# A change to a kernel

A Trainium2 kernel in Tile for eight cores. Each change is traced through the code before it is run; then its result is given, and at the end why.

## The inputs

From the reference program:

~~~python
kernel_name = 'mk_adj_resnorm_d1_adj_r2_447996'
_drawn_inputs = setup_float32
def setup_float32(seed: int=0):
    np.random.seed(seed)
    _w = jnp.asarray
    def _rec_inputs():
        import jax
        import jax.numpy as jnp
        _gk = jax.random.key(0)
        x = -0.0001538 + 1 * jax.random.normal(jax.random.fold_in(_gk, 1), (32, 256, 384), jnp.float32)
        _a = jax.random.bernoulli(jax.random.fold_in(_gk, 2), 0.03125, (32, 256, 256))
        _a = jnp.logical_or(_a, jnp.swapaxes(_a, -1, -2))
        _a = jnp.logical_or(_a, jnp.eye(256, dtype=bool))
        _af = _a.astype(jnp.float32)
        _af = _af * jax.random.uniform(jax.random.fold_in(_gk, 3), (32, 256, 256), jnp.float32, 0.05, 4.42607)
        adj = _af
        return (x, adj)
    x, adj = _rec_inputs()
    def _L0_gnn_setup():
        import jax, jax.numpy as jnp
        import numpy as np
        NUM_HEADS = 12
        HIDDEN = 384
        HEAD = HIDDEN // NUM_HEADS
        SCALE = HIDDEN ** (-0.5)
        key = jax.random.key(0)
        ks = jax.random.split(key, 8)
        B, N = (16, 256)
        std = HIDDEN ** (-0.5)
        return {'x': jax.random.normal(ks[0], (B, N, HIDDEN), dtype=jnp.float32), 'encoding_bias': jax.random.normal(ks[1], (B, N, N), dtype=jnp.float32), 'Wq': jax.random.normal(ks[2], (HIDDEN, HIDDEN), dtype=jnp.float32) * std, 'Wk': jax.random.normal(ks[3], (HIDDEN, HIDDEN), dtype=jnp.float32) * std, 'Wv': jax.random.normal(ks[4], (HIDDEN, HIDDEN), dtype=jnp.float32) * std, 'bv': jax.random.normal(ks[5], (HIDDEN,), dtype=jnp.float32) * 0.01, 'Wo': jax.random.normal(ks[6], (HIDDEN, HIDDEN), dtype=jnp.float32) * std, 'bo': jax.random.normal(ks[7], (HIDDEN,), dtype=jnp.float32) * 0.01}
    _L0_gnn_all = _L0_gnn_setup()
    _L0_gnn_in = {k: v for k, v in _L0_gnn_all.items() if k in ('Wq', 'Wk', 'Wv', 'bv', 'Wo', 'bo')}
    del _L0_gnn_all
    return {'x': x, 'adj': adj, 'L0_gnn_Wq': _L0_gnn_in['Wq'], 'L0_gnn_Wk': _L0_gnn_in['Wk'], 'L0_gnn_Wv': _L0_gnn_in['Wv'], 'L0_gnn_bv': _L0_gnn_in['bv'], 'L0_gnn_Wo': _L0_gnn_in['Wo'], 'L0_gnn_bo': _L0_gnn_in['bo']}
def setup_float32(seed=0):
    import zlib
    import numpy as np
    out = dict(_drawn_inputs(seed))
    spreads = {}
    factors = {'L0_gnn_bv': 5.199, 'L0_gnn_bo': 5.737}
    for name, (base, spread) in spreads.items():
        noise = np.random.default_rng([zlib.crc32(name.encode()), seed]).standard_normal(out[name].shape)
        drawn = base * np.exp(spread * noise) if base else spread * noise
        out[name] = jnp.asarray(drawn.astype(out[name].dtype))
    for name, factor in factors.items():
        out[name] = (out[name] * factor).astype(out[name].dtype)
    return out
def setup_inputs():
    return {k: jnp.asarray(v).astype(jnp.bfloat16) for k, v in setup_float32(0).items()}
~~~

## The kernel

This version passes the check below.

~~~python
import concourse.bass as bass
from concourse import mybir
from concourse.libnrt import (
    PhysicalAddress,
    get_dma_mask_from_physical,
    logical_to_physical_core_id,
)
from concourse.masks import make_identity
BF16 = mybir.dt.bfloat16
F32 = mybir.dt.float32
ALU = mybir.AluOpType
AF = mybir.ActivationFunctionType
ENG = mybir.EngineType
N_CORES = 8
B, N, H = 32, 256, 384
HEADS, HD = 12, 32
VW = HD + 2
ADJ_LIM, R_LO, R_HI = 30.0, 1e-30, 1e15
BPC = B // N_CORES
SCALE = H ** -0.5
EPS = 1e-5
def input_shard_spec():
    return {}
def bcast(ap, shape):
    return ap.broadcast_to(shape)
def kernel(tc, ins, outs):
    nc = tc.nc
    x, adj, out = ins["x"], ins["adj"], outs[0]
    w_in = {k: ins["L0_gnn_W" + k] for k in "qkvo"}
    with (
        tc.sbuf_pool(name="const", bufs=1) as const,
        tc.sbuf_pool(name="work", bufs=3) as work,
        tc.sbuf_pool(name="small", bufs=4) as small,
        tc.psum_pool(name="ps_s", bufs=1) as ps_s,
        tc.psum_pool(name="ps_o", bufs=1) as ps_o,
        tc.psum_pool(name="ps_m", bufs=2) as ps_m,
    ):
        ident = const.tile([128, 128], BF16, name="ident")
        make_identity(nc, ident[:])
        mhalf = const.tile([128, 2], F32, name="mhalf")
        nc.gpsimd.memset(mhalf[:], -0.5)
        xs = [const.tile([128, 2, H], BF16, name=f"xs{b}") for b in range(BPC)]
        xb = [const.tile([128, 2, H], BF16, name=f"xb{b}") for b in range(BPC)]
        adja = const.tile([128, BPC, 2, N], BF16, name="adja")
        adjs = [adja[:, b] for b in range(BPC)]
        recs = const.tile([128, BPC * 2, HEADS, 2], F32, name="recs")
        amax = const.tile([128, 1], F32, name="amax")
        amin = const.tile([128, 1], F32, name="amin")
        ajunk = const.tile([128, BPC * 2 * N], BF16, name="ajunk")
        okall = const.tile([128, N_CORES], F32, name="okall")
        okme = const.tile([128, 1], F32, name="okme")
        ones = const.tile([128, 1], F32, name="ones")
        nc.gpsimd.memset(okall[:], 1.0)
        nc.gpsimd.memset(ones[:], 1.0)
        wn = {(k, o): const.tile([128, H], BF16, name=f"w{k}{o}") for k in "qkvo" for o in range(3)}
        bvb = const.tile([128, H], BF16, name="bvb")
        bob = const.tile([128, H], BF16, name="bob")
        pid = {nc.sync: nc.sync.partition_id(), nc.scalar: nc.scalar.partition_id()}
        def load_w(eng, k, o):
            eng.dma_start(out=wn[k, o][:], in_=w_in[k][o * 128 : (o + 1) * 128, :])
        def load_x(eng, b):
            eng.dma_start(out=xs[b][:], in_=x[bass.ds(pid[eng] * BPC + b, 1)].rearrange("o (p t) h -> p (o t) h", t=2))
        def load_adj(eng, b):
            eng.dma_start(out=adjs[b], in_=adj[bass.ds(pid[eng] * BPC + b, 1)].rearrange("o (p t) m -> p (o t) m", t=2))
        load_w(nc.sync, "q", 0)
        load_x(nc.scalar, 0)
        load_w(nc.sync, "k", 0)
        load_adj(nc.scalar, 0)
        load_w(nc.sync, "v", 0)
        load_w(nc.scalar, "v", 1)
        load_w(nc.sync, "v", 2)
        nc.gpsimd.dma_start(out=bvb[:], in_=ins["L0_gnn_bv"][:].unsqueeze(0).broadcast_to([128, H]))
        load_w(nc.sync, "q", 1)
        load_w(nc.sync, "k", 1)
        load_w(nc.sync, "q", 2)
        load_w(nc.sync, "k", 2)
        load_x(nc.sync, 1)
        load_adj(nc.sync, 1)
        nc.gpsimd.dma_start(out=bob[:], in_=ins["L0_gnn_bo"][:].unsqueeze(0).broadcast_to([128, H]))
        for o in range(3):
            load_w(nc.sync, "o", o)
        for b in range(2, BPC):
            load_x(nc.sync, b)
            load_adj(nc.sync, b)
        v1 = [const.tile([128, 2, HEADS, VW], BF16, name=f"v1{b}") for b in range(BPC)]
        for b in range(BPC):
            nc.gpsimd.memset(v1[b][:, 0, :, HD:VW], 1.0)
            nc.gpsimd.memset(v1[b][:, 1, :, HD : HD + 1], 1.0)
            nc.gpsimd.memset(v1[b][:, 1, :, HD + 1 : VW], 0.0)
        xT = [const.tile([128, 3, N], BF16, name=f"xT{b}") for b in range(BPC)]
        wT = const.tile([128, 4, 3, H], BF16, name="wT")
        E = [const.tile([128, 2 * N], BF16, name=f"E{b}") for b in range(BPC)]
        qk = {(b, g): const.tile([128, 2, N], BF16, name=f"qk{b}{g}") for b in range(BPC) for g in range(3)}
        every = [const.tile([128, N_CORES, 2 * H], BF16, name=f"every{b}") for b in range(BPC)]
        wslot = {k: i for i, k in enumerate("qkvo")}
        def transpose_w(parts, copy):
            pt = ps_m.tile([128, len(parts), 3, 128], BF16, name="pm")
            for i, (k, o) in enumerate(parts):
                for ic in range(3):
                    nc.tensor.transpose(pt[:, i, ic, :], wn[k, o][:, ic * 128 : (ic + 1) * 128], ident[:])
            for i, (k, o) in enumerate(parts):
                copy(out=wT[:, wslot[k], :, o * 128 : (o + 1) * 128], in_=pt[:, i])
        def transpose_x(b):
            pt = ps_m.tile([128, 3, N], BF16, name="pm")
            for ic in range(3):
                for t in range(2):
                    nc.tensor.transpose(
                        pt[:, ic, t * 128 : (t + 1) * 128], xs[b][:, t, ic * 128 : (ic + 1) * 128], ident[:]
                    )
            nc.vector.tensor_copy(out=xT[b][:], in_=pt[:])
        def adj_exp(b):
            pt = ps_m.tile([128, 2, 2, 128], BF16, name="pm")
            for s in range(2):
                for t in range(2):
                    nc.tensor.transpose(
                        pt[:, s, t, :],
                        adjs[b][:, t, :].rearrange("p (m s) -> p s m", s=2)[:, s, :],
                        ident[:],
                    )
            nc.scalar.activation(out=E[b][:], in_=pt[:].rearrange("p a b c -> p (a b c)"), func=AF.Exp)
        def project_qk(b, g):
            pq = ps_m.tile([128, 2, N], F32, name="pm")
            for i in range(2):
                for ic in range(3):
                    nc.tensor.matmul(
                        pq[:, i, :],
                        lhsT=wT[:, i, ic, g * 128 : (g + 1) * 128],
                        rhs=xT[b][:, ic, :],
                        start=ic == 0,
                        stop=ic == 2,
                    )
            nc.scalar.copy(out=qk[b, g][:], in_=pq[:])
        def project_v(b, s):
            pv = ps_m.tile([128, H], F32, name="pm")
            for ic in range(3):
                nc.tensor.matmul(
                    pv[:],
                    lhsT=xT[b][:, ic, s * 128 : (s + 1) * 128],
                    rhs=wT[:, 2, ic, :],
                    start=ic == 0,
                    stop=ic == 2,
                )
            nc.vector.tensor_tensor(
                out=v1[b][:, s, :, 0:HD],
                in0=pv[:].rearrange("p (h d) -> p h d", d=HD),
                in1=bvb[:].rearrange("p (h d) -> p h d", d=HD),
                op=ALU.add,
            )
        def scores(b, g):
            ss = [ps_s.tile([128, 2, 2, N], F32, name=f"s_ps{hp}") for hp in range(2)]
            for s in range(2):
                for j in range(4):
                    r = slice(32 * j, 32 * j + 32)
                    nc.tensor.matmul(
                        ss[j // 2][:, j % 2, s, :],
                        lhsT=qk[b, g][r, 1, s * 128 : (s + 1) * 128],
                        rhs=qk[b, g][r, 0, :],
                        start=True,
                        stop=True,
                        tile_position=(32 * j, 0),
                    )
            pss = []
            for hp in range(2):
                p_sb = work.tile([128, 2, 2 * N], BF16, name="p_sb")
                nc.scalar.activation(
                    out=p_sb[:], in_=ss[hp][:].rearrange("p a b c -> p a (b c)"), func=AF.Exp, scale=SCALE
                )
                pss.append(p_sb)
            return pss
        def weigh(b, pss):
            pws = []
            for p_sb in pss:
                p_w = work.tile([128, 2, 2, N], BF16, name="p_w", bufs=4)
                nc.vector.tensor_tensor(
                    out=p_w[:].rearrange("p a b c -> p a (b c)"),
                    in0=p_sb[:],
                    in1=E[b][:].unsqueeze(1).broadcast_to([128, 2, 2 * N]),
                    op=ALU.mult,
                )
                pws.append(p_w)
            return pws
        def attend(b, g, pws, po):
            for j in range(4):
                h = g * 4 + j
                for t in range(2):
                    for s in range(2):
                        nc.tensor.matmul(
                            po[t][:, h, :],
                            lhsT=pws[j // 2][:, j % 2, s, t * 128 : (t + 1) * 128],
                            rhs=v1[b][:, s, h, :],
                            start=s == 0,
                            stop=s == 1,
                        )
        def normalize(b, po):
            on = work.tile([128, 2, H], BF16, name="on", bufs=2)
            for t in range(2):
                rec = recs[:, 2 * b + t]
                nc.vector.reciprocal(out=rec, in_=po[t][:, :, HD:VW])
                nc.vector.tensor_tensor(
                    out=on[:, t].rearrange("p (h d) -> p h d", d=HD),
                    in0=po[t][:, :, 0:HD],
                    in1=rec[:, :, 0:1].broadcast_to([128, HEADS, HD]),
                    op=ALU.mult,
                )
            return on
        def transpose_o(on):
            pt = ps_m.tile([128, 2, 3, 128], BF16, name="pm")
            oT = work.tile([128, 2, 3, 128], BF16, name="oT", bufs=2)
            for t in range(2):
                for c in range(3):
                    nc.tensor.transpose(pt[:, t, c, :], on[:, t, c * 128 : (c + 1) * 128], ident[:])
            nc.vector.tensor_copy(out=oT[:], in_=pt[:])
            return oT
        def output(b, t, oT, res):
            py = ps_m.tile([128, H], F32, name="pm")
            nc.tensor.matmul(py[:], lhsT=ident[:], rhs=xb[b][:, t, :], start=True, stop=False)
            for c in range(3):
                nc.tensor.matmul(py[:], lhsT=oT[:, t, c, :], rhs=wT[:, 3, c, :], start=False, stop=c == 2)
            layer_norm(py, res, t)
        def layer_norm(py, res, t):
            ysb = work.tile([128, H], F32, name="ysb", bufs=4)
            nc.scalar.copy(out=ysb[:], in_=py[:])
            st = small.tile([128, 6], F32, name="st")
            mv = small.tile([128, 2], F32, name="mv")
            nc.vector.bn_stats(out=st[:], in_=py[:])
            nc.vector.bn_aggr(out=mv[:], in_=st[:])
            veps = small.tile([128, 1], F32, name="veps")
            rstd = small.tile([128, 1], F32, name="rstd")
            nc.gpsimd.tensor_scalar(veps[:], mv[:, 1:2], EPS, None, ALU.add)
            nc.gpsimd.tensor_tensor(out=rstd[:], in0=veps[:], in1=mhalf[:, 0:1], op=ALU.pow)
            nc.gpsimd.tensor_scalar(res[:, t, :], ysb[:], mv[:, 0:1], rstd[:], ALU.subtract, ALU.mult)
        for b in range(BPC):
            nc.gpsimd.tensor_tensor(
                out=xb[b][:], in0=xs[b][:], in1=bob[:].unsqueeze(1).broadcast_to([128, 2, H]), op=ALU.add
            )
        ress = [const.tile([128, 2, H], BF16, name=f"res{b}") for b in range(BPC)]
        opened = []
        def exchange(cc, b):
            for arm in tc.SwitchCoreId([ENG.Pool, ENG.SP], n=128):
                rank = arm.logical % 8
                dst = logical_to_physical_core_id(arm.logical - rank, arm.node_id_4, trn_type="TRN2")
                if rank:
                    pa = PhysicalAddress.from_phys(dst)
                    cc.remote_dma(
                        every[b][:, rank, :],
                        ress[b][:].rearrange("p t h -> p (t h)"),
                        remote_sem=cc.sems[b],
                        pid=pa.pnc,
                        routing_id=pa.rid,
                        dma_engine_mask=get_dma_mask_from_physical(arm.pa.phys, dst),
                    )
                else:
                    cc.wait_entry_barrier(synchronizes=[every[b][:]])
                    inc = 0
                    for r in range(1, 8):
                        peer = logical_to_physical_core_id(arm.logical + r, arm.node_id_4, trn_type="TRN2")
                        inc += bin(get_dma_mask_from_physical(peer, dst)).count("1")
                    nc.sync.dma_start(out=out[b].rearrange("(p t) h -> p t h", t=2), in_=ress[b][:])
                    cc.wait_inc(cc.sems[b], inc, acquire=[every[b][:]])
                    nc.sync.dma_start(
                        out=out[:, :, :].rearrange("(r b) (p t) h -> p r b (t h)", b=BPC, t=2)[:, 1:, b, :],
                        in_=every[b][:, 1:, :],
                    )
        def check_adj():
            flat = adja[:].rearrange("p b t m -> p (b t m)")
            nc.vector.tensor_scalar(ajunk[:], flat, 1.0, 0.0, ALU.mult, ALU.max, accum_out=amax[:])
            nc.vector.tensor_scalar(ajunk[:], flat, 1.0, 0.0, ALU.mult, ALU.min, accum_out=amin[:])
        def check_rows():
            r, rh = (recs[:, :, :, i] for i in range(2))
            shape = [128, BPC * 2, HEADS]
            ge, ok, half, pad = (small.tile(shape, F32, name=n, bufs=1) for n in ("ge", "ok", "half", "pad"))
            okr = small.tile([128, 1], F32, name="okr", bufs=1)
            nc.vector.tensor_scalar(ge[:], r, R_LO, None, ALU.is_ge)
            nc.vector.scalar_tensor_tensor(ok[:], r, R_HI, ge[:], ALU.is_le, ALU.mult)
            nc.vector.tensor_scalar(half[:], rh, 1.0 / 128, None, ALU.is_equal)
            nc.vector.scalar_tensor_tensor(pad[:], r, 1.0 / 256, half[:], ALU.is_equal, ALU.mult)
            nc.vector.tensor_tensor(out=ok[:], in0=ok[:], in1=pad[:], op=ALU.subtract)
            nc.vector.tensor_reduce(out=okr[:], in_=ok[:], axis=mybir.AxisListType.XY, op=ALU.min)
            nc.vector.scalar_tensor_tensor(okr[:], amax[:], ADJ_LIM, okr[:], ALU.is_le, ALU.mult)
            nc.vector.scalar_tensor_tensor(okme[:], amin[:], -ADJ_LIM, okr[:], ALU.is_ge, ALU.mult)
        def exchange_ok(cc):
            for arm in tc.SwitchCoreId([ENG.Pool], n=128):
                rank = arm.logical % 8
                dst = logical_to_physical_core_id(arm.logical - rank, arm.node_id_4, trn_type="TRN2")
                if rank:
                    pa = PhysicalAddress.from_phys(dst)
                    cc.remote_dma(
                        okall[:, rank : rank + 1],
                        okme[:],
                        remote_sem=cc.sems[BPC],
                        pid=pa.pnc,
                        routing_id=pa.rid,
                        dma_engine_mask=get_dma_mask_from_physical(arm.pa.phys, dst),
                    )
                else:
                    inc = 0
                    for r in range(1, 8):
                        peer = logical_to_physical_core_id(arm.logical + r, arm.node_id_4, trn_type="TRN2")
                        inc += bin(get_dma_mask_from_physical(peer, dst)).count("1")
                    cc.wait_inc(cc.sems[BPC], inc, acquire=[okall[:]])
        def recompute(i):
            xi = work.tile([128, 2, H], BF16, name="f_x", bufs=1)
            ai = work.tile([128, 2, N], BF16, name="f_a", bufs=1)
            nc.sync.dma_start(out=xi[:], in_=x[bass.ds(i, 1)].rearrange("o (p t) h -> p (o t) h", t=2))
            nc.sync.dma_start(out=ai[:], in_=adj[bass.ds(i, 1)].rearrange("o (p t) m -> p (o t) m", t=2))
            xbi = work.tile([128, 2, H], BF16, name="f_xb", bufs=1)
            nc.gpsimd.tensor_tensor(
                out=xbi[:], in0=xi[:], in1=bob[:].unsqueeze(1).broadcast_to([128, 2, H]), op=ALU.add
            )
            xTi = work.tile([128, 3, N], BF16, name="f_xT", bufs=1)
            pt = ps_m.tile([128, 3, N], BF16, name="pm")
            for ic in range(3):
                for t in range(2):
                    nc.tensor.transpose(
                        pt[:, ic, t * 128 : (t + 1) * 128], xi[:, t, ic * 128 : (ic + 1) * 128], ident[:]
                    )
            nc.vector.tensor_copy(out=xTi[:], in_=pt[:])
            qki = work.tile([128, 3, 2, N], BF16, name="f_qk", bufs=1)
            for g in range(3):
                pq = ps_m.tile([128, 2, N], F32, name="pm")
                for w in range(2):
                    for ic in range(3):
                        nc.tensor.matmul(
                            pq[:, w, :],
                            lhsT=wT[:, w, ic, g * 128 : (g + 1) * 128],
                            rhs=xTi[:, ic, :],
                            start=ic == 0,
                            stop=ic == 2,
                        )
                nc.scalar.copy(out=qki[:, g], in_=pq[:])
            vi = work.tile([128, 2, H], BF16, name="f_v", bufs=1)
            for s in range(2):
                pv = ps_m.tile([128, H], F32, name="pm")
                for ic in range(3):
                    nc.tensor.matmul(
                        pv[:],
                        lhsT=xTi[:, ic, s * 128 : (s + 1) * 128],
                        rhs=wT[:, 2, ic, :],
                        start=ic == 0,
                        stop=ic == 2,
                    )
                nc.vector.tensor_tensor(out=vi[:, s], in0=pv[:], in1=bvb[:], op=ALU.add)
            resi = work.tile([128, 2, H], BF16, name="f_res", bufs=1)
            for t in range(2):
                on = work.tile([128, H], BF16, name="f_on", bufs=1)
                for g in range(3):
                    sp = ps_s.tile([128, 4, N], F32, name="s_ps0")
                    for j in range(4):
                        nc.tensor.matmul(
                            sp[:, j, :],
                            lhsT=qki[32 * j : 32 * j + 32, g, 0, t * 128 : (t + 1) * 128],
                            rhs=qki[32 * j : 32 * j + 32, g, 1, :],
                            start=True,
                            stop=True,
                            tile_position=(32 * j, 0),
                        )
                    a = work.tile([128, 4, N], F32, name="f_s", bufs=1)
                    mx, big, den, keep = (
                        small.tile([128, 4, 1], F32, name=n, bufs=1) for n in ("f_mx", "f_big", "f_den", "f_keep")
                    )
                    nc.vector.scalar_tensor_tensor(
                        a[:].rearrange("p j (m s) -> p j m s", s=2)[:, :, :, 0],
                        sp[:, :, 0:128],
                        SCALE,
                        ai[:, t, :].rearrange("p (m s) -> p s m", s=2)[:, 0:1, :].broadcast_to([128, 4, 128]),
                        ALU.mult,
                        ALU.add,
                    )
                    nc.vector.scalar_tensor_tensor(
                        a[:].rearrange("p j (m s) -> p j m s", s=2)[:, :, :, 1],
                        sp[:, :, 128:256],
                        SCALE,
                        ai[:, t, :].rearrange("p (m s) -> p s m", s=2)[:, 1:2, :].broadcast_to([128, 4, 128]),
                        ALU.mult,
                        ALU.add,
                    )
                    nc.vector.tensor_reduce(out=mx[:], in_=a[:], axis=mybir.AxisListType.X, op=ALU.max)
                    nc.vector.tensor_reduce(
                        out=big[:], in_=a[:], axis=mybir.AxisListType.X, op=ALU.max, apply_absolute_value=True
                    )
                    nc.vector.tensor_tensor(
                        out=a[:], in0=a[:], in1=mx[:].broadcast_to([128, 4, N]), op=ALU.subtract
                    )
                    nc.scalar.activation(out=a[:], in_=a[:], func=AF.Exp)
                    nc.vector.tensor_reduce(out=den[:], in_=a[:], axis=mybir.AxisListType.X, op=ALU.add)
                    nc.vector.tensor_scalar(keep[:], big[:], 0.0, None, ALU.not_equal)
                    nc.vector.reciprocal(out=den[:], in_=den[:])
                    nc.vector.tensor_tensor(out=den[:], in0=den[:], in1=keep[:], op=ALU.mult)
                    pn = work.tile([128, 4, N], BF16, name="f_p", bufs=1)
                    nc.vector.tensor_tensor(
                        out=pn[:], in0=a[:], in1=den[:].broadcast_to([128, 4, N]), op=ALU.mult
                    )
                    pp = ps_m.tile([128, 4, 2, 128], BF16, name="pm")
                    pT = work.tile([128, 4, 2, 128], BF16, name="f_pT", bufs=1)
                    for j in range(4):
                        for s in range(2):
                            nc.tensor.transpose(
                                pp[:, j, s, :], pn[:, j, :].rearrange("p (m s) -> p s m", s=2)[:, s, :], ident[:]
                            )
                    nc.vector.tensor_copy(out=pT[:], in_=pp[:])
                    oo = ps_o.tile([128, HEADS, VW], F32, name="po0")
                    for j in range(4):
                        h = 4 * g + j
                        for s in range(2):
                            nc.tensor.matmul(
                                oo[:, j, 0:HD],
                                lhsT=pT[:, j, s, :],
                                rhs=vi[:, s, h * HD : (h + 1) * HD],
                                start=s == 0,
                                stop=s == 1,
                            )
                    nc.vector.tensor_copy(
                        out=on[:, g * 128 : (g + 1) * 128].rearrange("p (j d) -> p j d", d=HD), in_=oo[:, 0:4, 0:HD]
                    )
                po = ps_m.tile([128, 3, 128], BF16, name="pm")
                oT = work.tile([128, 3, 128], BF16, name="f_oT", bufs=1)
                for c in range(3):
                    nc.tensor.transpose(po[:, c, :], on[:, c * 128 : (c + 1) * 128], ident[:])
                nc.vector.tensor_copy(out=oT[:], in_=po[:])
                py = ps_m.tile([128, H], F32, name="pm")
                nc.tensor.matmul(py[:], lhsT=ident[:], rhs=xbi[:, t, :], start=True, stop=False)
                for c in range(3):
                    nc.tensor.matmul(py[:], lhsT=oT[:, c, :], rhs=wT[:, 3, c, :], start=False, stop=c == 2)
                layer_norm(py, resi, t)
            nc.sync.dma_start(out=out[bass.ds(i, 1)].rearrange("o (p t) h -> p (o t) h", t=2), in_=resi[:])
        steps = [(b, g) for b in range(BPC) for g in range(3)]
        pos, pws, ons, oTs = {}, {}, {}, {}
        vcopy, acopy = nc.vector.tensor_copy, nc.scalar.copy
        with (
            tc.collective(replica_groups=[list(range(8))], shared_outs=[e[:] for e in every] + [okall[:]], sems=BPC + 1) as cc,
            tc.manual_schedule(engines={ENG.PE}),
        ):
            transpose_w([("q", 0), ("k", 0)], vcopy)
            transpose_x(0)
            project_qk(0, 0)
            pss = scores(0, 0)
            adj_exp(0)
            pws[0, 0] = weigh(0, pss)
            transpose_w([("v", 0), ("v", 1)], vcopy)
            transpose_w([("v", 2), ("q", 1)], vcopy)
            transpose_w([("k", 1), ("q", 2)], acopy)
            project_v(0, 0)
            project_v(0, 1)
            project_qk(0, 1)
            transpose_w([("k", 2), ("o", 0)], acopy)
            for i, (b, g) in enumerate(steps):
                if g == 0:
                    pos[b] = [ps_o.tile([128, HEADS, VW], F32, name=f"po{t}") for t in range(2)]
                if i == 6:
                    check_adj()
                if i + 1 < len(steps):
                    nb = steps[i + 1]
                    pws[nb] = weigh(nb[0], scores(*nb))
                if g == 0:
                    if b == 0:
                        project_qk(0, 2)
                        transpose_w([("o", 1), ("o", 2)], acopy)
                    if b + 1 < BPC:
                        transpose_x(b + 1)
                        adj_exp(b + 1)
                    if b > 0:
                        oTs[b - 1] = transpose_o(ons[b - 1])
                elif b > 0:
                    output(b - 1, g - 1, oTs[b - 1], ress[b - 1])
                    if g == 2:
                        exchange(cc, b - 1)
                if g > 0 and b + 1 < BPC:
                    project_v(b + 1, g - 1)
                attend(b, g, pws.pop((b, g)), pos[b])
                if b + 1 < BPC:
                    project_qk(b + 1, g)
                if g == 2:
                    ons[b] = normalize(b, pos[b])
            b = BPC - 1
            oTs[b] = transpose_o(ons[b])
            for t in range(2):
                output(b, t, oTs[b], ress[b])
            exchange(cc, b)
            check_rows()
            exchange_ok(cc)
        bad = small.tile([128, N_CORES], F32, name="bad", bufs=1)
        badp = small.tile([128, 1], F32, name="badp", bufs=1)
        badi = small.tile([1, 1], mybir.dt.int32, name="badi", bufs=1)
        nc.vector.tensor_copy(out=okall[:, 0:1], in_=okme[:])
        nc.vector.tensor_scalar(bad[:], okall[:], 1.0, None, ALU.not_equal)
        nc.vector.tensor_reduce(out=badp[:], in_=bad[:], axis=mybir.AxisListType.X, op=ALU.add)
        pb = ps_m.tile([1, 1], F32, name="pm")
        nc.tensor.matmul(pb[:], lhsT=badp[:], rhs=ones[:], start=True, stop=True)
        nc.vector.tensor_copy(out=badi[:], in_=pb[:])
        count = nc.values_load(badi[:], min_val=0, max_val=128 * N_CORES)
        with tc.If(count > 0):
            with tc.For_i(0, B) as i:
                recompute(i)
~~~

## The check

Each version is built for the chip and then run in the instruction-level simulator with its race detector on. The run must end, and the outputs must be finite and agree with the reference within bounds. A version can fail by a data race, a semaphore race, a deadlock, NaN or inf, wrong values, a read of memory that it has not written, or a refusal by the build. The simulator fills memory that was never written with NaN and refuses most reads of bytes that still belong to an earlier tile. Tile gives a tile its slot at its first write; tiles of one tag take their slots in the order in which the code first writes them, while other ready work may be reordered; a deadlock over slots is found when the kernel is built.

## Change 1, to the kernel above

~~~diff
--- before.py
+++ after.py
@@ -15,7 +15,7 @@
 B, N, H = 32, 256, 384
 HEADS, HD = 12, 32
 VW = HD + 2
-ADJ_LIM, R_LO, R_HI = 30.0, 1e-30, 1e15
+ADJ_LIM, R_LO, R_HI = 1.0, 1e-30, 1e15
 BPC = B // N_CORES
 SCALE = H ** -0.5
 EPS = 1e-5
~~~

### Trace

1. One hunk. `ADJ_LIM` goes from 30.0 to 1.0; `R_LO` and `R_HI` keep their values. It is read twice in `check_rows`, against `amax` and, negated, against `amin`. Through `okme` it reaches `okall`, `bad`, `count` and `tc.If(count > 0)`. No tile, tag, bank or semaphore changes.

2. Does the new limit alter the branch? `check_adj` leaves in `amax` the maximum per partition over 4*2*256 = 2048 entries. The inputs have about 6% nonzero entries, some 126 per partition, uniform between 0.05 and 4.43. All of them staying at or below 1.0 is practically impossible. So `okr` becomes 0 on every partition. `amin` is 0, which is at least -1.0, and `okme` = 1*0 = 0.

3. What is `count`? On rank 0 the other seven send zeros into `okall[:, 1:]`, and `tensor_copy(out=okall[:, 0:1], in_=okme[:])` fills column 0. `bad` is 1 in 128*8 places, `badp` is 8, and the matmul with `ones` gives 1024, equal to `max_val=128 * N_CORES`. On ranks 1 to 7 only column 0 is 0; the rest keep the memset 1.0, so `count` is 128. All eight cores enter the branch and run `recompute(0)` to `recompute(31)`. The verdict now rests on that body.

4. Is every input present? `x` and `adj` are indexed by global `i`, with an empty shard spec and `pid * BPC + b` used elsewhere, so each core has all 32 batches. `wT` slots q, k, v, o are filled by the six `transpose_w` calls; `bob`, `bvb`, `ident` and `mhalf` are written before.

5. Key order: `x` row 2p+t sits at column t*128+p of `xTi`. Score column s*128+m is key 2m+s. The two `scalar_tensor_tensor` calls put it at `[m, s]` of `a`, adding `ai` at 2m+s, so `a` is in natural order. For g=0, j=0 the transpose takes parity s, and `vi[:, s, 0:32]` holds keys 2p+s. For g=2, j=3, h is 11, columns 352:384. The orders agree. `out` uses the same (p t) form.

6. Values: the row maximum is subtracted, so `den` is at least 1 and its reciprocal finite. `keep` is 1 unless a whole row is zero, which the nonzero diagonal excludes. Adjacency enters additively, like `E = exp(adj)` in the main path. `layer_norm` is the shared helper. Nothing yields NaN.

7. PSUM: `sp` is [128, 4, 256] F32, 4 KiB, two banks. Heads j=0 and j=1 share a bank, with `tile_position=(0, 0)` and `(32, 0)`. In `scores` each j has its own 2 KiB. Is the shared bank a conflict? The Trainium skill's PSUM page says different row tiles may not access one bank at the same time and leaves synchronization to software. Nothing printed puts a wait between these two matmuls. On silicon this is a real hazard; whether the simulator's detector treats two matmuls of one in-order queue as a conflict is not shown. It stays open. As to data, each is a single `start=True` matmul on disjoint columns, and the TensorE page has matmuls complete in program order; clearing bits leaves the neighbour's data.

8. Other banks: `oo` reuses `po0`; head groups are finished one after another (s=0 start, s=1 stop), so a later start clears only bits of finished groups. `pp` is 4*2*128*2 = 2 KiB, one bank. `py` is read by ScalarE and VectorE; Tile orders a same-bank pair of engines.

9. Does `out` get written twice unordered? Rank 0 wrote it in `exchange` from `nc.sync`; the last write of `recompute` names the same DRAM tensor, a write after write that Tile tracks. Iterations i=0, 15 and 31 write separate batches. The default back edge drains and barriers, so single-buffered tiles such as `f_x` are free at the next trip. Whether other cores' `out` is separate is not printed; per-core tensors would make it harmless.

10. Build: the branch body was already compiled in the passing version, so slots, space and operand rules are unchanged. The semaphores of `cc` were waited on before the branch.

11. Weighing: the constant forces the fallback on all cores, and by steps 5 and 6 that path computes the same function. The riskiest access is the row-tile bank sharing in `sp`; queue order and disjoint columns keep its data, without excluding a reported bank conflict. The likelier forecast is a pass, with a data race as the main alternative.

Verdict before the run: it passes the check (chance of passing: 62 in 100).

### Result

The version failed with a data race.

~~~text
concourse.bass_interp.WorkerRaceCondition: Worker process crashed during simulation: 6 (exit code 1)
Worker 6 raised bass_rust.PsumBankConflict: PSUM bank conflict (core 5): PE WRITE(s_ps0_2019) and the earlier PE WRITE(s_ps0_2019) both use PSUM bank 0, partitions 0-31, and nothing orders them: the earlier instruction is PE instruction #1089 and engine PE is only synchronized with PE instructions through #1069. PSUM collision: two Tensor Engine matmuls from different row tiles (stationary operands at SBUF partitions 0 and 32, tiling mode 32x128) write the same PSUM bank quadrant (partitions 0-127 and 0-127) without ordering. The PE array runs different row tiles of one tiling mode concurrentl [cut]
Prior Instruction I-2020 :  PE Matmult out=[dt.float32@s_ps0_2019_set:[[1024, 128], [1, 256]]] in=[dt.bfloat16@f_qk_1981_set+256:[[1536, 32], [1, 256]], dt.bfloat16@f_qk_1981_set:[[1536, 32], [1, 128]]] start_tensor_calc=True stop_tensor_calc=True tile_size=(32, 128) tile_position=(0, 0) ldweights=False  layer=timed_kernel
Current Instruction I-2021 :  PE Matmult out=[dt.float32@s_ps0_2019_set+256:[[1024, 128], [1, 256]]] in=[dt.bfloat16@f_qk_1981_set+49408:[[1536, 32], [1, 256]], dt.bfloat16@f_qk_1981_set+49152:[[1536, 32], [1, 128]]] start_tensor_calc=True stop_tensor_calc=True tile_size=(32, 128) tile_position=(32, 0) ldweights=False  layer=timed_kernel
Prior Instruction Traceback:
File "kernel.py", line 493, in kernel
recompute(i)
File "kernel.py", line 349, in recompute
nc.tensor.matmul(
Current Instruction Traceback:
File "kernel.py", line 493, in 
~~~

## Trying a fix

Step 7 named this pair: I-2020 (j=0, row 0) and I-2021 (j=1, row 32) write offsets 0 and 256 of `s_ps0_2019`, bank 0. Core 5 reports it; the message is cut. Heads 2 and 3 repeat it. Each head needs its own bank, as `scores` provides.

~~~diff
--- before.py
+++ after.py
@@ -345,8 +345,8 @@
                 on = work.tile([128, H], BF16, name="f_on", bufs=1)
                 for g in range(3):
-                    sp = ps_s.tile([128, 4, N], F32, name="s_ps0")
+                    sps = [ps_s.tile([128, 2, 2, N], F32, name=f"s_ps{hp}") for hp in range(2)]
                     for j in range(4):
                         nc.tensor.matmul(
-                            sp[:, j, :],
+                            sps[j // 2][:, j % 2, 0, :],
                             lhsT=qki[32 * j : 32 * j + 32, g, 0, t * 128 : (t + 1) * 128],
                             rhs=qki[32 * j : 32 * j + 32, g, 1, :],
@@ -359,20 +359,14 @@
                         small.tile([128, 4, 1], F32, name=n, bufs=1) for n in ("f_mx", "f_big", "f_den", "f_keep")
                     )
-                    nc.vector.scalar_tensor_tensor(
-                        a[:].rearrange("p j (m s) -> p j m s", s=2)[:, :, :, 0],
-                        sp[:, :, 0:128],
-                        SCALE,
-                        ai[:, t, :].rearrange("p (m s) -> p s m", s=2)[:, 0:1, :].broadcast_to([128, 4, 128]),
-                        ALU.mult,
-                        ALU.add,
-                    )
-                    nc.vector.scalar_tensor_tensor(
-                        a[:].rearrange("p j (m s) -> p j m s", s=2)[:, :, :, 1],
-                        sp[:, :, 128:256],
-                        SCALE,
-                        ai[:, t, :].rearrange("p (m s) -> p s m", s=2)[:, 1:2, :].broadcast_to([128, 4, 128]),
-                        ALU.mult,
-                        ALU.add,
-                    )
+                    for hp in range(2):
+                        for s in range(2):
+                            nc.vector.scalar_tensor_tensor(
+                                a[:, 2 * hp : 2 * hp + 2, :].rearrange("p j (m s) -> p j m s", s=2)[:, :, :, s],
+                                sps[hp][:, :, 0, s * 128 : (s + 1) * 128],
+                                SCALE,
+                                ai[:, t, :].rearrange("p (m s) -> p s m", s=2)[:, s : s + 1, :].broadcast_to([128, 2, 128]),
+                                ALU.mult,
+                                ALU.add,
+                            )
                     nc.vector.tensor_reduce(out=mx[:], in_=a[:], axis=mybir.AxisListType.X, op=ALU.max)
                     nc.vector.tensor_reduce(
~~~

Each [128, 2, 2, N] tile spans two banks and gives each head 2 KiB, so no two row tiles meet in one. The tags and sizes are those of `scores`, so PSUM stays at eight banks. Four vector calls fill all of `a` and read only written halves. The remaining risk is a second fault later in the fallback, which had never run past this point; a pass is still the likelier result. Chance of passing: 85 in 100.

The patched version passed the check.

The run confirms that separate banks clear the conflict and that the fallback, still taken with `ADJ_LIM` at 1.0, gives outputs within bounds; the patched version was not run on a chip. The patch cures the fault and adds no wait between the four score matmuls. It gives up compactness: `sps` holds both tags of `ps_s` and leaves half of each of four banks unused, with four vector calls in place of two.

## Why change 1 failed

The deciding rule is on the Trainium skill's PSUM page: different row tiles may not access one bank at the same time, and software must order them. Queue order does not do so. Before the change the branch protected these lines: `tc.If(count > 0)` was not taken, so the body was built but never executed.

The fault is real on a chip too: the same page records error 1004 for such writes at four or more fp32 columns per matmul, and these have 256.

The trace in hindsight. Step 7 found the place and called it a real hazard on silicon, but left the detector open and leaned on matmuls completing in program order. Completion order does not keep concurrent row tiles apart. Step 11 then held that queue order and disjoint columns keep the data, which is unsupported for the same reason, and ranked the conflict below a pass. Since the check has a race detector and steps 2 and 3 had shown that the branch runs, the hazard should have set the forecast. The layout of `scores`, `ss[j // 2][:, j % 2, s, :]`, which puts the four row tiles of one s into four banks, was the spacing to compare with.

Step 10's remark that the branch body "was already compiled" holds for the build but says nothing of execution. The counts of steps 2 and 3 (2048 entries, 1024, 128) hold. The conclusions of steps 5 and 6 on key order and finite values are supported by the patched version, which keeps `ADJ_LIM` at 1.0, so it still takes the branch, and whose outputs agree with the reference within bounds.

To carry over. When a changed threshold makes a guarded fallback run, check that body as new code: for matmuls of one tiling mode with different row `tile_position`, add up the bytes of each output and see whether two unordered row tiles fall in one 2 KiB PSUM bank on the same 32-partition quadrant.
